# A change to a kernel

A Trainium2 kernel in Tile. Each change is traced through the code before it is run; then its result is given, and at the end why.

## The inputs

The reference program's inputs, by name, type and shape:

~~~text
x: float32 [16, 112, 256]
ctx_1024: float32 [16, 375, 256]
L0_xattn_Wq: float32 [256, 256]
L0_xattn_bq: float32 [256]
L0_xattn_Wk: float32 [256, 256]
L0_xattn_bk: float32 [256]
L0_xattn_Wv: float32 [256, 256]
L0_xattn_bv: float32 [256]
L0_ffn_w_router: float32 [256, 8]
L0_ffn_w_gating: float32 [256, 8]
L0_ffn_w_gate: float32 [8, 256, 1024]
L0_ffn_w_up: float32 [8, 256, 1024]
L0_ffn_w_down: float32 [8, 1024, 256]
~~~

## The kernel

This version passes the check below. Parts that the changes do not touch are left out, as marked.

~~~python
from contextlib import ExitStack
import concourse.bass as bass
import concourse.tile as tile
from concourse import mybir
from concourse.masks import make_identity
from concourse._compat import with_exitstack
F32 = mybir.dt.float32
FR = mybir.dt.float32r
AF = mybir.ActivationFunctionType
ALU = mybir.AluOpType
ET = mybir.EngineType
AX = mybir.AxisListType
PSUM = bass.MemoryType.PSUM
X_A11, X_A12, X_A22, X_S1, X_S2, X_S3, X_S4 = range(7)
W_B11, W_B22, W_B21, W_T1, W_T2, W_T3, W_T4 = range(7)
PROD = {
    1: (X_A11, W_B11),
    2: (X_A12, W_B21),
    3: (X_S4, W_B22),
    4: (X_A22, W_T4),
    5: (X_S1, W_T1),
    6: (X_S2, W_T2),
    7: (X_S3, W_T3),
}
class Line:
    LAG = {"PE": 0.2, "SP": 0.1}
    SECOND = 0.5
    def __init__(self, rings):
        self.ops = []
        self.writers = {}
        self.uses = {}
        self.rings = rings
        self.made = {r: [] for r in rings}
        self.home = {}
    def op(self, eng, cost, pri, emit, reads=(), writes=(), new=(), waits=(), kb=0, port=False):
        n = len(self.ops)
        if not isinstance(eng, tuple):
            eng, cost, go = (eng,), (cost,), emit
            emit = lambda e: go()
# ... lines 40 to 51 left out
    def run(self):
        ops = self.ops
        end, on, free = {}, {}, {}
        left = set(range(len(ops)))
        line = []
        wire = 2.0
        def gone(k):
            u = self.uses[k]
            return max(end[i] for i in u) if all(i in end for i in u) else None
        def room(ring, tag, now):
            r = self.rings[ring]
            made = self.made[ring]
            if isinstance(r, int):
                if len(made) < r:
                    return 0.0, len(made)
                t = gone(made[-r])
                return (None, None) if t is None else (t, len(made))
            best = (None, None)
            for name in r if tag is None else (tag if isinstance(tag, tuple) else (tag,)):
                last = [k for k in made if self.home[k] == name]
                t = gone(last[-1]) if last else 0.0
                if t is not None and (best[0] is None or max(t, now) <= best[0]):
                    best = (max(t, now), name)
            return best
        while left:
            ready = {}
            for n in left:
                engs, costs, pri, emit, deps, new, kb, port = ops[n]
                if any(d not in end for d in deps):
                    continue
                for e, cost in zip(engs, costs):
                    t = max(
                        (end[d] + (0.0 if on[d] == e else self.LAG.get(on[d], 0.1)) for d in deps), default=0.0
                    )
                    homes = {}
                    for ring, key, *tag in new:
                        r, home = room(ring, tag[0] if tag else None, max(t, free.get(e, 0.0)) - 0.1)
                        if r is None:
                            t = None
                            break
                        t = max(t, r + 0.1 if r else r)
                        homes[key] = home
                    if t is not None:
                        if port:
                            t = max(t, free.get("port", 0.0))
                        if e != engs[0]:
                            t += self.SECOND
                        ready.setdefault(e, []).append((t, pri, n, homes, cost))
            best = None
            for e, c in ready.items():
                at = max(free.get(e, 0.0), min(x[0] for x in c))
                x = min((x for x in c if x[0] <= at + 0.02), key=lambda x: (x[1], x[2]))
                if best is None or at < best[0]:
                    best = (at, e, x)
# ... lines 106 to 142 left out
):
    nc = tc.nc
    P = 128
    B, TQ, D = x.shape
    TK = cx.shape[1]
    E, _, FF = w_gate.shape
    KC = D // P
    NJ = FF // (2 * P)
    NT = B * TQ
    KT = 125
    NK = TK // KT
    G = 4
    GT = G * TQ
    NH = 2
    HT = NT // NH
    HB = B // NH
    N = HT // 2
    NTT = HT // P
    SCALE = 1.0 / 16.0
    EPS = 1e-5
    out_f = out.rearrange("b t d -> (b t) d")
    cpool = ctx.enter_context(tc.tile_pool(name="const", bufs=1))
    fpool = ctx.enter_context(tc.tile_pool(name="ffn", bufs=2))
    spool = ctx.enter_context(tc.tile_pool(name="small", bufs=3))
    pspool = ctx.enter_context(tc.tile_pool(name="ps", bufs=1, space=PSUM))
    ctx.enter_context(tc.manual_schedule(engines={ET.PE, ET.DVE, ET.Activation, ET.Pool}))
    V, GP = nc.vector, nc.gpsimd
    PASSES = ((0, 0), (0, 1), (1, 0))
    def f(t):
        return t.bitcast(F32)
    def psum(tag, name):
        return pspool.tile([P, 512], F32, tag=tag, name=name)
    def shaped(t, shape):
        n = 1
        for d in shape[1:]:
            n *= d
        v = t[: shape[0], :n]
        return v.rearrange("p (a b) -> p a b", a=shape[1]) if len(shape) == 3 else v
    BUFS = {"w": 8, "d": 4, "hhi": 4, "hlo": 4, "s": 11, "v1": 2, "raw": 3, "rawd": 2, "tt": 2, "y": 3}
    AHEAD = {"w": 32, "d": 16, "hhi": 48, "hlo": 32}
    def buf(tag, shape, name, dtype=F32):
        if tag in AHEAD:
            fpool.tile([P, AHEAD.pop(tag)], F32, tag=f"ahead_{tag}", name=f"ahead_{tag}", bufs=1)
        return fpool.tile(shape, dtype, tag=tag, name=name, bufs=BUFS[tag])
# ... lines 187 to 189 left out
    ident = cpool.tile([P, P], F32, name="ident")
    make_identity(nc, ident)
    nhalf = cpool.tile([P, G], F32, name="nhalf")
    nc.vector.memset(nhalf, -0.5)
    warm = cpool.tile([P, G], F32, name="warm")
    ones = cpool.tile([1, P], F32, name="ones")
    nc.vector.memset(ones, 1.0)
    xs_hi = [[cpool.tile([P, N], FR, name=f"xs_hi{h}{i}") for i in range(7)] for h in range(NH)]
    xs_lo = [[cpool.tile([P, N], FR, name=f"xs_lo{h}{i}") for i in range(7)] for h in range(NH)]
    pairs = [(h, b, min(2, NTT - 2 * b)) for h in range(NH) for b in range((NTT + 1) // 2)]
    accs = {(h, b): cpool.tile([P, n, D], F32, name=f"acc{h}{b}") for h, b, n in pairs}
    acc = [accs[h, b][:, i, :] for h, b, n in pairs for i in range(n)]
    cw = cpool.tile([P, NT // P, E], F32, name="cw")
    r_sb = cpool.tile([P, KC], F32, name="r_sb")
    bqk_b = cpool.tile([P, 1], F32, name="bqk_b")
    wr = cpool.tile([P, KC, 2 * E], F32, name="wr")
    WF = 2 * 7 * P
# ... lines 207 to 224 left out
    b_b = buf("rawd", [P, 2, D], "b_b")
    wv = buf("rawd", [P, KC, D], "wv")
    junk = acc[-1]
    bkb = buf("y", [P, D], "bkb").rearrange("p (k q) -> p k q", k=KC)
    def blocks_of_x(h, c0, c1):
        return [x1T[h][:, k, s * N + c0 : s * N + c1] for s in range(2) for k in range(KC)]
    def sum_x(h, i, c0=0, c1=N):
        a11, a12, a21, a22 = blocks_of_x(h, c0, c1)
        s1, s2, s3, s4 = (sx[:, k, c0:c1] for k in range(4))
        o, u, v, op = {
            X_S1: (s1, a21, a22, ALU.add), X_S2: (s2, s1, a11, ALU.subtract),
            X_S3: (s3, a11, a21, ALU.subtract), X_S4: (s4, a12, s2, ALU.subtract),
        }[i]
        nc.vector.tensor_tensor(o, u, v, op=op)
    def block_x(h, i, c0, c1):
        a11, a12, a21, a22 = blocks_of_x(h, c0, c1)
        blocks = {X_A11: a11, X_A12: a12, X_A22: a22}
        return blocks[i] if i in blocks else sx[:, i - X_S1, c0:c1]
    def split_hi(h, i, c0=0, c1=N):
        nc.scalar.copy(xs_hi[h][i][:, c0:c1], block_x(h, i, c0, c1))
    def split_lo(h, i, c0=0, c1=N):
        nc.gpsimd.tensor_sub(xs_lo[h][i][:, c0:c1], block_x(h, i, c0, c1), f(xs_hi[h][i][:, c0:c1]))
    steps = [(e, h, j, m) for e in range(E) for h in range(NH) for j in range(NJ) for m in range(2)]
    PER = 2 * NJ
    NW = E * PER
    wts = {}
    wds = {}
    raws = {}
    rawds = {}
    tts = {}
    def load_raw(k):
        e, i = divmod(k, PER)
        j, m = divmod(i, 2)
        fs = slice(2 * j * P, (2 * j + 2) * P)
        raw = buf("raw", [P, 4, P], f"raw{k}")
        nc.sync.dma_start(
            raw.rearrange("p (k s) f -> p k (s f)", k=KC),
            (w_gate, w_up)[m][e, :, fs].rearrange("(k p) f -> p k f", p=P),
        )
        raws[k] = raw
    def load_rawd(q):
        e, j = divmod(q, NJ)
        fs = slice(2 * j * P, (2 * j + 2) * P)
        rawds[q] = buf("rawd", [P, 2, D], f"rawd{q}")
        nc.sync.dma_start(rawds[q], w_down[e, fs, :].rearrange("(s p) d -> p s d", p=P))
    def load_t(k):
        b12, b11, b22, b21 = (raws[k][:, i, :] for i in range(4))
        tt = buf("tt", [P, 4, P], f"tt{k}")
        t1, t2, t3, t4 = (tt[:, i, :] for i in range(4))
        nc.gpsimd.tensor_sub(t1, b12, b11)
        nc.gpsimd.tensor_sub(t3, b22, b12)
        nc.gpsimd.tensor_sub(t2, b22, t1)
        nc.gpsimd.tensor_sub(t4, b21, t2)
        tts[k] = tt
    def wparts(k):
        return ((slice(0, 3), raws[k][:, 1:4]), (slice(3, 7), tts[k]))
    def load_hi(k, part):
        if k not in wts:
            t = buf("w", [P, 2, 7, P], f"w{k}", FR)
            wts[k] = (t[:, 0], t[:, 1])
        d, w = wparts(k)[part]
        nc.scalar.copy(wts[k][0][:, d], w)
    def load_lo(k, *parts):
        for part in parts or (0, 1):
            d, w = wparts(k)[part]
            nc.gpsimd.tensor_sub(wts[k][1][:, d], w, f(wts[k][0][:, d]))
    def load_d(q, *parts):
        for part in parts or (0, 1):
            if part == 0:
                t = buf("d", [P, 2, 2, D], f"wd{q}", FR)
                wds[q] = (t[:, 0], t[:, 1])
                nc.scalar.copy(t[:, 0], rawds[q])
            else:
                nc.gpsimd.tensor_sub(wds[q][1], rawds[q], f(wds[q][0]))
    todo = {}
    def plan(n, what, k):
        todo.setdefault((n, what), []).append(k)
    EARLY = 3
    for k in range(NW):
        e, i = divmod(k, PER)
        if e == 0:
            if i < EARLY:
                continue
            n = i - 2
            if i > EARLY:
                plan(n - 2, "raw", k)
        else:
            n = 2 * PER * (e - 1) + PER + (2, 4, 6, 7, 8, 10, 12, 13)[i]
            plan(n - 2, "raw", k)
        if k > EARLY:
            plan(n - 1, "t", k)
        plan(n, "hi", k)
        plan(n + 1, "lo", k)
    for q in range(E * NJ):
        e, j = divmod(q, NJ)
        if q == 0:
            continue
        n = 2 * j + 1 if e == 0 else 2 * PER * (e - 1) + PER + 2 * j + 7
        plan(n - 3, "rawd", q)
        plan(n, "d", q)
    def due(n, what, *more):
        for k in todo.pop((n, what), ()):
            {"raw": load_raw, "rawd": load_rawd, "t": load_t, "lo": load_lo, "d": load_d,
             "hi": load_hi}[what](k, *more)
    downs = []
    banks = {}
    done = {}
    def down_group():
        n, h, q, fi, t, hs, first, last = downs.pop(0)
        e = q // NJ
        if (h, e) not in banks:
            banks[(h, e)] = {}
        bk_ = banks[(h, e)]
        opening = t // 2 not in bk_
        if opening:
            gather(t // 2)
            bk_[t // 2] = psum(f"D{t // 2}", f"pd{h}_{e}_{t // 2}")
        pd = bk_[t // 2][:, (t % 2) * D : (t % 2 + 1) * D]
        for s, (a, w) in enumerate(PASSES):
            nc.tensor.matmul(
                pd, hs[a][:, t * P : (t + 1) * P], wds[q][w][:, fi, :],
                start=(opening and s == 0), stop=(last and s == 2), skip_group_check=True,
            )
        if last:
            done.setdefault(t // 2, []).append((h, e, t, pd))
    def gather(bank):
        if len(done.get(bank, ())) < min(2, NTT - 2 * bank):
            return
        for h, e, t, pd in done.pop(bank):
            tt = h * NTT + t
            nc.vector.scalar_tensor_tensor(
                acc[tt], pd, cw[:, tt, e : e + 1], acc[tt], op0=ALU.mult, op1=ALU.add
            )
        if e == E - 1:
            t0 = (h * NTT + 2 * bank) * P
            a = accs[h, bank]
            nc.sync.dma_start(
                out_f[t0 : t0 + a.shape[1] * P, :].rearrange("(t p) d -> p t d", p=P), a
            )
    def prod(n, ps, i, start, stop):
        e, h, j, m = steps[n]
        w_ = wts[e * PER + 2 * j + m]
        xi, wi = PROD[i]
        for s, (w, a) in enumerate(PASSES):
            nc.tensor.matmul(
                ps, w_[w][:, wi, :], (xs_hi, xs_lo)[a][h][xi],
                start=(start and s == 0), stop=(stop and s == 2), skip_group_check=True,
            )
    KEEP = 7
    def unwritten(d):
        n, _, _, fi, t = d[:5]
        halves = ((0,), (0, 1), (1,))[(t > 2) + (t > 3)]
        return n == newest[0] and any(f"hlo{T}{1 - fi}" in carry for T in halves)
    newest = [None]
    owed = [0]
    def fill(k, old_only=False):
        owed[0] += k
        while owed[0] and len(downs) > KEEP and not unwritten(downs[0]) and not (
            old_only and downs[0][0] == newest[0]
        ):
            down_group()
            owed[0] -= 1
        if len(downs) <= KEEP:
            owed[0] = 0
    sg = {}
    def tmp(tag, n):
        return buf(tag, [P, N], f"{tag}_{n}")
    def silu(n, blk, src, own=True):
        s = src if own else tmp("s", f"{n}s{blk[0]}")
        nc.scalar.activation(s, src, AF.Silu)
        sg[blk] = s
    carry = {}
    def finish(*names):
        for name in names:
            if name in carry:
                carry.pop(name)()
    def parts(hid, blk):
        T, F = blk
        return [t[:, T * N : (T + 1) * N] for t in hid[F]]
    def keep_hidden(hid, blk):
        hi, lo = parts(hid, blk)
        s = sg[blk]
        nc.scalar.copy(hi, s)
        carry["hlo%d%d" % blk] = lambda: nc.vector.tensor_sub(lo, s, f(hi))
    waiting = []
    def offer(n=1):
        while n and waiting:
            try:
                next(waiting[0])
                n -= 1
            except StopIteration:
                waiting.pop(0)
    def begin(n):
        for what in ("lo", "raw", "rawd", "t"):
            due(n, what)
        hi_now = todo.pop((n, "hi"), ())
        def hi(part):
            for k in hi_now:
                load_hi(k, part)
        hid = None
        if n % 2:
            hid = [
                (buf("hhi", [P, HT], f"hhi{n}_{F}", FR), buf("hlo", [P, HT], f"hlo{n}_{F}", FR)) for F in range(2)
            ]
        return hi, hid
    def leave(hid, blk):
        hi, lo = parts(hid, blk)
        s = sg[blk]
        carry["hhi%d%d" % blk] = lambda: nc.scalar.copy(hi, s)
        carry["hlo%d%d" % blk] = lambda: nc.vector.tensor_sub(lo, s, f(hi))
    def hide(blk, src):
        nc.vector.tensor_mul(sg[blk], sg[blk], src)
    def second_step():
        n = 1
        hi, hid = begin(n)
        pb, pc, pe = (psum(t, f"p{t}{n}")[:, :N] for t in "BCE")
        pa = e0["pa1"]
        offer()
        finish("silu01")
        prod(n, pb, 6, True, True)
        w16 = tmp("s", f"{n}w")
        nc.vector.tensor_add(w16, e0["v11"], pb)
        newest[0] = n
        offer()
        hi(0)
        prod(n, pc, 5, True, False)
        prod(n, pa, 2, False, True)
        hi(1)
        due(n, "d")
        prod(n, pe, 7, True, True)
        u3 = tmp("s", f"{n}u")
        nc.vector.tensor_add(u3, w16, pe)
        c22 = tmp("s", f"{n}c22")
        nc.vector.tensor_add(c22, u3, pc)
        prod(n, pb, 4, True, True)
        nc.vector.tensor_add(u3, u3, pb)
        hide((0, 0), pa)
        offer(2)
        keep_hidden(hid, (0, 0))
        prod(n, pc, 3, False, True)
        nc.vector.tensor_add(w16, w16, pc)
        hide((1, 1), c22)
        leave(hid, (1, 1))
        offer(2)
        hide((1, 0), u3)
        leave(hid, (1, 0))
        hide((0, 1), w16)
        leave(hid, (0, 1))
        queue_downs(n, hid)
    def step(n):
        e, h, j, m = steps[n]
        up = m == 1
        hi, hid = begin(n)
        pb, pc, pe = (psum(t, f"p{t}{n}")[:, :N] for t in "BCE")
        pa = psum("A", f"pA{n}")[:, :N]
        if up:
            gather(2)
            gather(3)
        offer()
        prod(n, pa, 1, True, False)
        nc.scalar.copy(pb, pa)
        offer()
        prod(n, pc, 5, True, False)
        p5 = tmp("v1", f"{n}p5")
        nc.scalar.copy(p5, pc)
        if up:
            newest[0] = n
        else:
            if n > 2:
                finish("hhi11", "hlo00", "hlo01")
            gather(0)
        fill(2, not up)
        prod(n, pb, 6, False, True)
        nc.scalar.copy(pe, pb)
        w16 = tmp("v1", f"{n}w")
        nc.vector.tensor_copy(w16, pb)
        if n == 2:
            hi(0)
        finish("hhi01", "hhi11", "hhi10")
        if n > 2:
            hi(0)
        offer()
        prod(n, pa, 2, False, True)
        if up:
            hide((0, 0), pa)
            hi(1)
            due(n, "d")
        else:
            silu(n, (0, 0), pa, False)
            hi(1)
        prod(n, pc, 3, False, True)
        c12 = tmp("s", f"{n}c12")
        nc.vector.tensor_add(c12, w16, pc)
        offer()
        fill(1, not up)
        prod(n, pe, 7, False, False)
        if up:
            keep_hidden(hid, (0, 0))
        else:
            silu(n, (0, 1), c12)
        c22 = tmp("s", f"{n}c22")
        nc.vector.tensor_add(c22, p5, pe)
        offer()
        if up:
            hide((0, 1), c12)
            keep_hidden(hid, (0, 1))
        else:
            finish("hlo00", "hlo01", "hlo11", "hlo10")
        fill(4, not up)
        if not up:
            gather(1)
        prod(n, pe, 4, False, True)
        if up:
            hide((1, 1), c22)
            leave(hid, (1, 1))
            hide((1, 0), pe)
            leave(hid, (1, 0))
            queue_downs(n, hid)
        else:
            silu(n, (1, 1), c22)
            silu(n, (1, 0), pe, False)
        offer()
    def queue_downs(n, hid):
        e, h, j, m = steps[n]
        order = [(0, t) for t in range(3)] + [(1, t) for t in range(NTT)] + [(0, t) for t in range(3, NTT)]
        seen = set()
        for F, t in order:
            last = j == NJ - 1 and t in seen
            seen.add(t)
            downs.append((n, h, e * NJ + j, 1 - F, t, hid[F], j == 0, last))
    BANKS = ("A", "B", "C", "E", "D0", "D1", "D2", "D3")
    line = Line({
        "bank": BANKS, "xg": 3, "ctx": 11, "xnT0": 1, "xnT1": 1, "qk0": 2, "qk1": 2, "ctT": 6, "p": 2,
        "pT": 3, "aT": 2, "x1": 3, "x1n": 2, "tt": 2, "raw": 3,
    })
    op = line.op
    banks_of = {}
    def copy_on(e, out, src):
        if e == "ACT":
            nc.scalar.copy(out, src)
        else:
            nc.vector.tensor_copy(out, src)
    EITHER = ("ACT", "DVE")
    def bank(key, shape):
        if key not in banks_of:
            name = "_".join(str(x) for x in key)
            banks_of[key] = psum(line.home[key], f"ps_{name}")
        return shaped(banks_of[key], shape)
    def own(bufs, key):
        return bufs[line.home[key] % len(bufs)]
    def many(name, *shape):
        return cpool.tile([P, *shape], F32, name=name)
    stx, mvx = many("stx", B, nc.vector.BN_STATS_DIM), many("mvx", B, nc.vector.BN_AGGR_DIM)
    st1, mv1 = many("st1", B, nc.vector.BN_STATS_DIM), many("mv1", B, nc.vector.BN_AGGR_DIM)
    rsx, nmx, rs1, nm1, cs = (many(n, B) for n in ("rsx", "nmx", "rs1", "nm1", "cs"))
    low, total = (many(n, B) for n in ("low", "total"))
    def load(pri, kb, emit, key, new=(), queue="SP"):
        op(queue, 0.45, pri, emit, writes=(key,), new=new, kb=kb)
    def row(queue, t, v):
        queue.dma_start(t[:1], v.rearrange("(o d) -> o d", o=1))
    def weight(queue, t, w):
        queue.dma_start(t, w.rearrange("(c p) d -> p c d", p=P))
    def load_router():
        nc.sync.dma_start(wr[:, :, :E], w_router.rearrange("(c p) e -> p c e", p=P))
        nc.sync.dma_start(wr[:, :, E:], w_gating.rearrange("(c p) e -> p c e", p=P))
    def load_x(g):
        nc.sync.dma_start(own(xg_b, ("xg", g)), x[g * G : (g + 1) * G].rearrange("b t d -> t b d"))
    def load_ctx(b):
        t = own(ctx_b, ("ctx", b))
        src = cx[b].rearrange("(p c) d -> p c d", c=NK)
        nc.sync.dma_start(t[:TQ], src[:TQ])
        nc.sync.dma_start(t[TQ:], src[TQ:])
    def load_x0(i):
        t = own(xg_b, ("xg", 0))
        nc.sync.dma_start(t[:, i : i + 2, :], x[i : i + 2].rearrange("b t d -> t b d"))
    def x_loaded(g):
        if g:
            op("SP", 0.45, 4 * g - 6, lambda: load_x(g), new=(("xg", ("xg", g)),), kb=448)
            return
        op("SP", 0.45, -22, lambda: load_x0(0), writes=("x0",), new=(("xg", ("xg", 0)),), kb=224)
        op("SP", 0.45, -22, lambda: load_x0(2), writes=(("xg", 0),), kb=224)
    def ctx_loaded(b):
        op("SP", 0.85, b - 3.5, lambda: load_ctx(b), new=(("ctx", ("ctx", b)),), kb=375)
    WARM = 7
    def idle():
        t = psum("A", "idle")
        for _ in range(WARM):
            nc.tensor.matmul(t, zero[:, :P], zero, start=True, stop=True)
    op("PE", 0.43 * WARM + 1.2, -50, idle)
    x_loaded(0)
    load(-19, 256, lambda: weight(nc.scalar, wn[:, 0], Wq), "wn0", queue="ACT")
    load(-18, 256, lambda: weight(nc.sync, wn[:, 1], Wk), "wn1")
    load(-17, 1, lambda: row(nc.scalar, b_b[:, 0], bq), "bq0", queue="ACT")
    load(-17, 1, lambda: row(nc.scalar, b_b[:, 1], bk), "bk0", queue="ACT")
    load(-17, 1, lambda: row(nc.scalar, bv_b, bv), "bv0", queue="ACT")
    op("ACT", 1.5, -16, lambda: nc.scalar.activation(warm, nhalf, AF.Exp), writes=("exp",))
    ctx_loaded(0)
    ctx_loaded(1)
    load(-1.9, 256, lambda: weight(nc.sync, wv, Wv), "wv")
    load(1.0, 16, load_router, "wr")
    for b in range(2, B):
        ctx_loaded(b)
    for g in range(1, B // G):
        x_loaded(g)
    def spread(name, t, pri):
        k = ("b", name)
        op("PE", 0.45, pri, lambda: nc.tensor.matmul(bank(k, [P, D]), ones, t[:1], start=True, stop=True),
           reads=(name + "0",), new=(("bank", k),))
        op("ACT", 0.38, pri, lambda: nc.scalar.copy(t, bank(k, [P, D])), reads=(k,), writes=(name,))
    spread("bk", b_b[:, 1], -15)
    spread("bq", b_b[:, 0], -14)
    spread("bv", bv_b, -13)
    def turn_bias():
        for j in range(KC):
            nc.tensor.transpose(bank(("bkb",), [P, D])[:, j * P : (j + 1) * P], b_b[:, 1, j * P : (j + 1) * P], ident)
    op("PE", 0.22, -12, turn_bias, reads=("bk",), new=(("bank", ("bkb",)),))
    op("ACT", 0.38, -5, lambda: nc.scalar.copy(bkb.rearrange("p k q -> p (k q)"), bank(("bkb",), [P, D])),
       reads=(("bkb",),), writes=("bkb",))
    def turned(s, j):
        k = ("w", s, j)
        def turn():
            for i in range(KC):
                nc.tensor.transpose(
                    bank(k, [P, D])[:, i * P : (i + 1) * P], wn[:, s, i, j * P : (j + 1) * P], ident
                )
        op("PE", 0.22, -10, turn, reads=(f"wn{s}",), new=(("bank", k),))
        op("ACT", 0.31, -10, lambda: nc.scalar.copy(wT[:, s, j, :], bank(k, [P, D])),
           reads=(k,), writes=(("wT", s, j),))
    def joined(i):
        k = ("m", i)
        def join():
            for j in range(KC):
                nc.tensor.matmul(
                    bank(k, [P, D]), wT[:, 0, j, i * P : (i + 1) * P], wT[:, 1, j, :],
                    start=(j == 0), stop=(j == KC - 1),
                )
        op("PE", 0.87, -9, join, reads=[("wT", s, j) for s in range(2) for j in range(KC)],
           new=(("bank", k),))
        op("ACT", 0.37, -9,
           lambda: nc.scalar.activation(m_sb[:, i, :], bank(k, [P, D]), AF.Copy, scale=SCALE),
           reads=(k,), writes=("m",))
    def dotted(u, v, out, key, *reads):
        def dot():
            nc.vector.tensor_tensor_reduce(
                out=junk, in0=u, in1=v, scale=SCALE, scalar=0.0, op0=ALU.mult, op1=ALU.add,
                accum_out=out,
            )
        op("DVE", 0.52, -4, dot, reads=reads, writes=(key,), port=True)
    def key_bias():
        for j in range(KC):
            nc.tensor.matmul(
                bank(("vb",), [P, D]), bkb[:, j, :], wT[:, 0, j, :],
                start=(j == 0), stop=(j == KC - 1),
            )
# ... lines 679 to 692 left out
    def group(g):
# ... lines 694 to 696 left out
        def stats(i):
            b = g * G + i
            nc.vector.bn_stats(stx[:TQ, b, :], xt()[:, i, :])
            nc.vector.bn_aggr(mvx[:TQ, b, :], stx[:TQ, b, :])
        for part in ((0, 1), (2, 3)) if g == 0 else (range(G),):
# ... lines 702 to 706 left out
            op("DVE", 0.18, pri,
               lambda of=of: nc.vector.tensor_scalar_add(rsx[:TQ, of], mvx[:TQ, of, 1], EPS),
               reads=(("st", *k),), writes=(("va", *k),))
            op("POOL", 0.55 + 0.165 * (len(part) - 1), pri,
               lambda of=of, n=len(part): nc.gpsimd.tensor_tensor(
                   rsx[:TQ, of], rsx[:TQ, of], nhalf[:TQ, :n], op=ALU.pow),
               reads=(("va", *k),), writes=(("rs", *k),))
# ... lines 714 to 717 left out
        def norm(i):
            if i % 2 == 0:
                xn_t[g, i // 2] = buf("tt", [TQ, 2, D], f"xn{g}_{i}")
            b = g * G + i
            if g == 0 and i % 2:
                nc.vector.tensor_scalar(
                    xn_t[g, i // 2][:, i % 2, :], xt()[:, i, :], mvx[:TQ, b, 0:1], rsx[:TQ, b : b + 1],
# ... lines 725 to 731 left out
        for i in range(G):
            key = ("xn", g, i // 2)
            by_dve = g == 0 and i % 2
            reads = [("nm", g, i), "x0" if g == 0 and i < 2 else ("xg", g)]
            if i % 2:
                reads.append(("xno", g, i // 2))
# ... lines 738 to 748 left out
        def turn(k):
            for i in range(G):
                nc.tensor.transpose(
                    bank(("xT", g, k), [P, GT])[:, i * TQ : (i + 1) * TQ],
                    xn_t[g, i // 2][:, i % 2, k * P : (k + 1) * P], ident[:TQ, :TQ],
                )
# ... lines 755 to 759 left out
        def project(m):
            for k in range(KC):
                nc.tensor.matmul(
                    bank(("qk", g, m, 0), [P, GT]), m_sb[:, k, m * P : (m + 1) * P], xnT_b[k],
                    start=(k == 0), stop=(k == KC - 1),
                )
# ... lines 766 to 773 left out
        def bias(i):
            b = g * G + i
            nc.vector.tensor_tensor_reduce(
                out=junk[:TQ], in0=xn_t[g, i // 2][:, i % 2, :], in1=v_b[:TQ], scale=1.0, scalar=0.0,
                op0=ALU.mult, op1=ALU.add, accum_out=cs[:TQ, b : b + 1],
            )
# ... lines 780 to 785 left out
    def batch(b):
        g, i = divmod(b, G)
        some = (BANKS[4:],) if b >= B - 2 else ()
        col = slice(b, b + 1)
        ct = lambda: own(ctx_b, ("ctx", b))
# ... lines 791 to 796 left out
        def turn(k):
            for c in range(NK):
                nc.tensor.transpose(
                    bank(("cT", b, k), [P, TK])[:, c * KT : (c + 1) * KT],
                    ct()[:, c, k * P : (k + 1) * P], ident[:KT, :KT],
                )
# ... lines 803 to 806 left out
        def score():
            for k in range(KC):
                nc.tensor.matmul(
                    bank(("sc", b), [TQ, TK]), own(qk_b[k], ("qk", g, k))[:, i * TQ : (i + 1) * TQ], ctT(k),
                    start=(k == 0), stop=(k == KC - 1),
                )
        op("PE", 1.33, b, score, reads=(("ctT", b, 0), ("ctT", b, 1), ("qk", g, 0), ("qk", g, 1)),
           new=(("bank", ("sc", b), *some),))
        op("DVE", 0.57, b,
           lambda: nc.vector.reduce_max(top(), bank(("sc", b), [TQ, TK]), axis=AX.X, negate=True),
# ... lines 817 to 825 left out
        def turn_p():
            for c in range(NK):
                nc.tensor.transpose(
                    bank(("pp", b), [KT, NK, TQ])[:, c, :], p()[:, c * KT : (c + 1) * KT], ident[:TQ, :TQ]
                )
        op("PE", 0.33, b, turn_p, reads=(("p", b),), new=(("bank", ("pp", b), *some),))
        op(EITHER, (0.45, 0.48), b, lambda e: copy_on(e, pT(), bank(("pp", b), [KT, NK, TQ])),
           reads=(("pp", b),), new=(("pT", ("pT", b)),))
        op("DVE", 0.16, b, lambda: nc.vector.reciprocal(total[:TQ, col], total[:TQ, col]),
           reads=(("p", b),), writes=(("rl", b),))
        def mix_ctx():
            for k in range(KC):
                for c in range(NK):
                    nc.tensor.matmul(
                        bank(("aa", b), [P, KC, TQ])[:, k, :], ct()[:, c, k * P : (k + 1) * P], pT()[:, c, :],
                        start=(c == 0), stop=(c == NK - 1),
                    )
        op("PE", 1.35, b, mix_ctx, reads=(("pT", b), ("ctx", b)), new=(("bank", ("aa", b), *some),))
        op(EITHER, (0.36, 0.4), b, lambda e: copy_on(e, aT()[:, 0], bank(("aa", b), [P, KC, TQ])),
           reads=(("aa", b),), new=(("aT", ("aT", b)),))
# ... lines 846 to 848 left out
        def project():
            for k in range(KC):
                for s, (a, w) in enumerate(PASSES):
                    nc.tensor.matmul(
                        bank(("po", b), [TQ, D]), aT()[:, a, k, :], (wv_hi, wv_lo)[w][:, k, :],
                        start=(k == 0 and s == 0), stop=(k == KC - 1 and s == 2),
                    )
        op("PE", 0.75, b, project, reads=(("aT", b), ("aTl", b), "wvb"), new=(("bank", ("po", b), *some),))
        op("DVE", 0.5, b,
           lambda: nc.vector.scalar_tensor_tensor(
# ... lines 859 to 861 left out
        def keep():
            t0 = b * TQ
            while t0 < (b + 1) * TQ:
                tt, p0 = divmod(t0, P)
                n = min(P - p0, (b + 1) * TQ - t0)
                nc.sync.dma_start(acc[tt][p0 : p0 + n, :], x1()[t0 - b * TQ : t0 - b * TQ + n, :])
                t0 += n
        op("SP", 0.9, b - 10, keep, reads=(("x1", b),), kb=112)
        def stats():
            nc.vector.bn_stats(st1[:TQ, b, :], x1())
            nc.vector.bn_aggr(mv1[:TQ, b, :], st1[:TQ, b, :])
            nc.vector.tensor_scalar_add(rs1[:TQ, col], mv1[:TQ, b, 1:2], EPS)
            nc.vector.tensor_scalar_mul(nm1[:TQ, col], mv1[:TQ, b, 0:1], -1.0)
# ... lines 875 to 879 left out
        def norm():
            t[0] = buf("y", [TQ, D], f"x1n{b}")
            nc.scalar.activation(
                t[0], x1(), AF.Identity, bias=nm1[:TQ, col], scale=rs1[:TQ, col]
            )
# ... lines 885 to 888 left out
        def turn_x1():
            for k in range(KC):
                nc.tensor.transpose(
                    bank(("xx", b), [P, KC, TQ])[:, k, :], t[0][:, k * P : (k + 1) * P], ident[:TQ, :TQ]
                )
        op("PE", 0.21, b, turn_x1, reads=(("x1n", b),), new=(("bank", ("xx", b), *some),))
        h, at = divmod(b, HB)
        op(EITHER, (0.36, 0.4), b,
# ... lines 897 to 903 left out
    lgs = [spool.tile([P, NTT, 2, E], F32, tag=f"lg{h}", name=f"lg{h}", bufs=1) for h in range(NH)]
    lmx = spool.tile([P, NTT, 2], F32, tag="lmx", name="lmx", bufs=1)
    lpr = spool.tile([P, NTT, E], F32, tag="lpr", name="lpr", bufs=1)
    lps = spool.tile([P, NTT], F32, tag="lps", name="lps", bufs=1)
    def route(h):
# ... lines 909 to 911 left out
        def logits(j):
            for k in range(KC):
                nc.tensor.matmul(
                    bank(key, [P, NTT, 2 * E])[:, j, :], x1T[h][:, k, j * P : (j + 1) * P], wr[:, k, :],
                    start=(k == 0), stop=(k == KC - 1),
                )
        for j in range(NTT):
            b0, b1 = j * P // TQ, (j * P + P - 1) // TQ
            op("PE", 0.46, pri, lambda j=j: logits(j),
               reads=["wr"] + [("x1T", h * HB + b) for b in range(b0, b1 + 1)] + ([key] if j else []),
               writes=((key,) if j else ()), new=(() if j else (("bank", key, *((BANKS[4:],) if h else ())),)))
        op("ACT", 0.26, pri,
           lambda: nc.scalar.copy(lg, bank(key, [P, NTT, 2 * E]).rearrange("p j (s e) -> p j s e", s=2)),
           reads=(key,), writes=(("l", h),))
        def shift():
            nc.vector.reduce_max(lmx, lg, axis=AX.X)
            nc.vector.tensor_sub(lg, lg, lmx.unsqueeze(3).to_broadcast([P, NTT, 2, E]))
        op("DVE", 0.9, pri, shift, reads=[("l", h)] + ([("cw", 0)] if h else []), writes=(("ls", h),))
        def exps():
            nc.scalar.activation(lg[:, :, 0, :], lg[:, :, 0, :], AF.Exp)
            nc.scalar.activation(lg[:, :, 1, :], lg[:, :, 1, :], AF.Exp, scale=10.0)
        op("ACT", 0.5, pri, exps, reads=(("ls", h),), writes=(("le", h), "exp"))
        def sums():
            nc.vector.reduce_sum(lmx, lg, axis=AX.X)
            nc.vector.reciprocal(lmx, lmx)
        def shares():
            nc.vector.tensor_mul(lg, lg, lmx.unsqueeze(3).to_broadcast([P, NTT, 2, E]))
            nc.vector.tensor_mul(lpr, lg[:, :, 0, :], lg[:, :, 1, :])
        def rest():
            nc.vector.reduce_sum(lps, lpr, axis=AX.X)
            nc.vector.tensor_scalar_add(lps, lps, 1e-9)
            nc.vector.reciprocal(lps, lps)
        def weights():
            nc.vector.tensor_mul(
                cw[:, h * NTT : (h + 1) * NTT, :], lpr, lps.unsqueeze(2).to_broadcast([P, NTT, E])
            )
        if h:
            tail.extend((sums, shares, rest, weights))
            return
        op("DVE", 0.5, pri + 12, sums, reads=(("le", h),), writes=(("w1", h),))
        op("DVE", 0.55, pri + 12, shares, reads=(("w1", h),), writes=(("w2", h),))
        op("DVE", 0.6, pri + 12, rest, reads=(("w2", h),), writes=(("w3", h),))
        op("DVE", 0.3, pri + 12, weights, reads=(("w3", h),), writes=(("cw", h),))
    def split(h, i, pri, *reads):
        op("ACT", 0.57, pri, lambda: split_hi(h, i), reads=reads, writes=(("xh", h, i),))
        op("POOL", 1.12, pri, lambda: split_lo(h, i), reads=(("xh", h, i),) + reads, writes=(("xs", h, i),))
    early = lambda h: [("x1T", h * HB + b) for b in range(HB // 2)]
    late = lambda h: [("x1T", h * HB + b) for b in range(HB // 2, HB)]
    route(0)
    for h in range(NH):
        for i in (X_A11, X_A12):
            split(h, i, (6.5, 28)[h], *early(h))
    for n, i in enumerate((X_S1, X_S2, X_S3, X_S4)):
        op("DVE", 0.63, 9.5 + 0.1 * n, lambda i=i: sum_x(0, i),
           reads=early(0) + late(0) + [("sx", k) for k in (X_S1, X_S2, X_S3, X_S4)[:n]], writes=(("sx", i),),
           port=True)
    for i in (X_S2, X_S1, X_S3, X_A22, X_S4):
        split(0, i, 10.5, *late(0), *([("sx", i)] if i != X_A22 else []))
    route(1)
    M = N // 2
    there = [("x1T", HB + b) for b in (0, 1, HB // 2, HB // 2 + 1)]
    SUMS = (X_S1, X_S2, X_S3, X_S4)
    for n, i in enumerate(SUMS):
        op("DVE", 0.36, 29 + 0.1 * n, lambda i=i: sum_x(1, i, 0, M),
           reads=there + [("sx1", k) for k in SUMS[:n]] + [("xs", 0, k) for k in SUMS], writes=(("sx1", i),),
           port=True)
    for i in (X_A22, X_S1, X_S2, X_S3, X_S4):
        of = there + ([("sx1", i)] if i != X_A22 else [])
        op("ACT", 0.37, 29, lambda i=i: split_hi(1, i, 0, M), reads=of, writes=(("xh1", i),))
        op("POOL", 0.62, 29, lambda i=i: split_lo(1, i, 0, M), reads=[("xh1", i)] + of, writes=(("xs1", i),))
    PLACES = {
        0: [("xg", 1), ("ctx", 9)], 1: [("xg", 2), ("ctx", 10)], 2: [("x1T", b) for b in range(HB)],
    }
    raw_of = {}
    for k in range(EARLY):
        pri = 11 + k
        op("SP", 0.45, pri - 3, lambda k=k: load_raw(k), new=(("raw", ("raw", k)),), kb=256)
        op("POOL", 1.9, pri, lambda k=k: load_t(k), reads=(("raw", k), ("xnd", B // G - 1)), new=(("tt", ("t", k)),))
        for part in range(2):
            op("ACT", (0.52, 0.63)[part], pri, lambda k=k, part=part: load_hi(k, part),
               reads=(("raw", k), ("t", k)) + ((("wh", k - 1 + part),) if k + part else ()), writes=(("wh", k),),
               waits=PLACES[k])
        for part in range(2):
            op("POOL", (1.02, 1.31)[part], pri, lambda k=k, part=part: load_lo(k, part),
               reads=(("wh", k), ("raw", k), ("t", k)), writes=(("w", k),))
    op("SP", 0.45, 11, lambda: load_raw(EARLY), new=(("raw", ("raw", EARLY)),), kb=256)
    op("POOL", 1.9, 29.5, lambda: load_t(EARLY), reads=(("raw", EARLY),), new=(("tt", ("t", EARLY)),))
    op("SP", 0.45, 9, lambda: load_rawd(0), writes=("rawd",), waits=("bq", "bk"), kb=256)
    op("ACT", 0.63, 13.5, lambda: load_d(0, 0), reads=("rawd",), writes=("d0h",), waits=("wn0", "wn1"))
    op("POOL", 1.3, 13.5, lambda: load_d(0, 1), reads=("rawd", "d0h"), writes=("d0",))
    e0 = {}
    def first(tag, i, start, stop):
        if tag not in e0:
            e0[tag] = bank(("first", tag), [P, N])
        prod(0, e0[tag], i, start, stop)
    def P1(tag, i, start, stop, reads=(), fresh=False):
        key = ("first", tag)
        xi = PROD[i][0]
        op("PE", 0.61, 30, lambda: first(tag, i, start, stop),
           reads=(("xs", 0, xi), ("w", 0)) + tuple(reads) + (() if fresh else (key,)),
           writes=(() if fresh else (key,)), new=((("bank", key, tag),) if fresh else ()))
    tail_s = [("ctT", b, k) for b in range(B - 3, B) for k in range(KC)]
    def v1_():
        e0["v1"] = tmp("v1", 0)
        nc.scalar.copy(e0["v1"], e0["A"])
    def add(out, u, v, *reads, waits=()):
        def go():
            if out not in e0:
                e0[out] = tmp("s", f"0{out}")
            nc.vector.tensor_add(e0[out], e0[u], e0[v])
        op("DVE", 0.63, 30, go, reads=reads, writes=((out, len(reads), v),), waits=waits)
        return (out, len(reads), v)
    P1("A", 1, True, False, fresh=True)
    op("ACT", 0.54, 30, v1_, reads=(("first", "A"),), writes=("v1",),
       waits=[("aT", B - 2), ("aTl", B - 2)])
    P1("B", 6, True, True, fresh=True)
    w16 = add("w", "v1", "B", "v1", ("first", "B"), waits=tail_s)
    P1("C", 5, True, False, fresh=True)
    P1("A", 2, False, True, reads=("v1",))
    def silu0():
        silu(0, (0, 0), e0["A"], False)
    op("ACT", 1.9, 30, silu0, reads=(("first", "A"), "exp", w16), writes=("silu0",))
    P1("E", 7, True, True, fresh=True)
    u3 = add("u", "w", "E", w16, ("first", "E"))
    c22 = add("c22", "u", "C", u3, ("first", "C"))
    P1("B", 4, True, True, reads=(w16,))
    c21 = add("c21", "u", "B", u3, ("first", "B"), c22)
    P1("C", 3, False, True, reads=(c22,))
    c12 = add("c12", "w", "C", u3, c21, ("first", "C"), c22)
    op("ACT", 0.58, 30, lambda: silu(0, (1, 1), e0["c22"]), reads=(c22, c21, "silu0"), writes=("silu11",))
    op("ACT", 0.58, 30, lambda: silu(0, (1, 0), e0["c21"]), reads=(c21, "silu11"), writes=("silu10",))
    def second():
        e0["pa1"] = bank(("second",), [P, N])
        prod(1, e0["pa1"], 1, True, False)
    def v1_second():
        e0["v11"] = tmp("v1", 1)
        nc.scalar.copy(e0["v11"], e0["pa1"])
    op("PE", 0.61, 31, second, reads=(("w", 1), ("xs", 0, X_A11)), new=(("bank", ("second",), BANKS[4:]),))
    line.uses["second",].append(None)
    op("ACT", 0.54, 31, v1_second, reads=(("second",), "v1"), writes=("v11",), waits=[("aT", B - 1), ("aTl", B - 1)])
    line.run()
    carry["silu01"] = lambda: silu(0, (0, 1), e0["c12"])
    for what in ("raw", "rawd"):
        due(0, what)
    def later(what, *blocks):
        return lambda: [what(1, i, M, N) for i in blocks]
    REST = {
        3: [later(sum_x, X_S1, X_S2), later(split_hi, X_A22, X_S1), later(split_lo, X_A22), later(sum_x, X_S3),
            later(split_hi, X_S2), later(sum_x, X_S4)],
        4: [later(split_lo, X_S1), later(split_hi, X_S3), later(split_lo, X_S2), later(split_hi, X_S4),
            later(split_lo, X_S3), later(split_lo, X_S4)],
        7: tail[:1], 8: tail[1:2], 9: tail[2:3], 10: tail[3:],
    }
    def parts_of(pieces):
        for piece in pieces:
            piece()
            yield
    for n in range(1, len(steps)):
        if n in REST:
            waiting.append(parts_of(REST[n]))
        step(n) if n > 1 else second_step()
        offer()
        assert not waiting
    KEEP = 0
    finish("hhi11", "hhi10", "hlo00", "hlo01", "hlo11", "hlo10")
    while downs:
        down_group()
        for bank_ in range(4):
            gather(bank_)
    assert not todo, todo
_INS = [
    "x", "ctx_1024", "L0_xattn_Wq", "L0_xattn_bq", "L0_xattn_Wk", "L0_xattn_bk", "L0_xattn_Wv",
    "L0_xattn_bv", "L0_ffn_w_router", "L0_ffn_w_gating", "L0_ffn_w_gate", "L0_ffn_w_up",
    "L0_ffn_w_down",
]
_OUTS = [((16, 112, 256), "float32")]
def kernel(**inputs):
    import numpy as _np
    import concourse.bacc as _bacc
    import concourse.tile as _tile
    from concourse import mybir as _mybir
    from concourse.bass_utils import run_bass_kernel_spmd as _run
    nc = _bacc.Bacc("TRN2", target_bir_lowering=False, num_devices=1)
    arrays, args = {}, []
    for name in _INS:
        a = _np.ascontiguousarray(inputs[name])
        arrays[f"in_{name}_dram"] = a
        args.append(
            nc.dram_tensor(
                f"in_{name}_dram", a.shape, _mybir.dt.from_np(a.dtype), kind="ExternalInput"
            ).ap()
        )
    for i, (shape, dtype) in enumerate(_OUTS):
        dt = _mybir.dt.from_np(_np.dtype(dtype))
        args.append(nc.dram_tensor(f"out_{i}_dram", shape, dt, kind="ExternalOutput").ap())
    with _tile.TileContext(nc) as tc:
        kernel_body(tc, *args)
    r = _run(nc, [arrays], core_ids=[0])
    got = tuple(r.results[0][f"out_{i}_dram"] for i in range(len(_OUTS)))
    return got[0]
~~~

## The check

Each version is built for the chip and then run in the instruction-level simulator with its race detector on. The run must end, and the outputs must be finite and agree with the reference within bounds. A version can fail by a data race, a semaphore race, a deadlock, NaN or inf, wrong values, a read of memory that it has not written, or a refusal by the build. The simulator fills memory that was never written with NaN and refuses most reads of bytes that still belong to an earlier tile. Tile gives a tile its slot at its first write; tiles of one tag take their slots in the order in which the code first writes them, while other ready work may be reordered; a deadlock over slots is found when the kernel is built. The race detector takes semaphore waits and drains, with what follows from them, as order. Queue order serves between TensorE's matmuls and transposes, except in the row-tile case below; on another engine it does not order a compute instruction's write after an earlier compute instruction's read, whatever the distance. It also counts as data races, when nothing orders them, two engines on one PSUM bank and 32-partition quadrant, reads included; two matmuls from different row tiles of one tiling mode into one bank and quadrant; and two Pool instructions in which different Q7 cores both read or both write the same 16 partitions, the cores being counted from each operand's start partition. A wait on an engine's compute instruction covers its earlier compute instructions. Most reads of SBUF or PSUM bytes last written under another tensor's name are refused, padding included.

## Change 1, to the kernel above

~~~diff
--- before.py
+++ after.py
@@ -347,15 +347,18 @@
             )
         if last:
             done.setdefault(t // 2, []).append((h, e, t, pd))
-    def gather(bank):
-        if len(done.get(bank, ())) < min(2, NTT - 2 * bank):
+    added = {}
+    def gather(bank, some=False):
+        size = min(2, NTT - 2 * bank)
+        if len(done.get(bank, ())) < (1 if some else size):
             return
         for h, e, t, pd in done.pop(bank):
             tt = h * NTT + t
             nc.vector.scalar_tensor_tensor(
                 acc[tt], pd, cw[:, tt, e : e + 1], acc[tt], op0=ALU.mult, op1=ALU.add
             )
-        if e == E - 1:
+            added[h, bank, e] = added.get((h, bank, e), 0) + 1
+        if e == E - 1 and added[h, bank, e] == size:
             t0 = (h * NTT + 2 * bank) * P
             a = accs[h, bank]
             nc.sync.dma_start(
@@ -475,8 +478,7 @@
         e, h, j, m = steps[n]
         up = m == 1
         hi, hid = begin(n)
-        pb, pc, pe = (psum(t, f"p{t}{n}")[:, :N] for t in "BCE")
-        pa = psum("A", f"pA{n}")[:, :N]
+        pa, pb, pc = (psum(t, f"p{t}{n}")[:, :N] for t in "ABC")
         if up:
             gather(2)
             gather(3)
@@ -487,14 +489,15 @@
         prod(n, pc, 5, True, False)
         p5 = tmp("v1", f"{n}p5")
         nc.scalar.copy(p5, pc)
+        finish("fourth")
         if up:
             newest[0] = n
         else:
             if n > 2:
                 finish("hhi11", "hlo00", "hlo01")
             gather(0)
-        fill(2, not up)
         prod(n, pb, 6, False, True)
+        pe = psum("E", f"pE{n}")[:, :N]
         nc.scalar.copy(pe, pb)
         w16 = tmp("v1", f"{n}w")
         nc.vector.tensor_copy(w16, pb)
@@ -516,7 +519,6 @@
         c12 = tmp("s", f"{n}c12")
         nc.vector.tensor_add(c12, w16, pc)
         offer()
-        fill(1, not up)
         prod(n, pe, 7, False, False)
         if up:
             keep_hidden(hid, (0, 0))
@@ -528,25 +530,29 @@
         if up:
             hide((0, 1), c12)
             keep_hidden(hid, (0, 1))
+            hide((1, 1), c22)
+            leave(hid, (1, 1))
+            queue_downs(n, hid)
         else:
             finish("hlo00", "hlo01", "hlo11", "hlo10")
-        fill(4, not up)
+            silu(n, (1, 1), c22)
+        fill(7, not up)
         if not up:
             gather(1)
-        prod(n, pe, 4, False, True)
-        if up:
-            hide((1, 1), c22)
-            leave(hid, (1, 1))
-            hide((1, 0), pe)
-            leave(hid, (1, 0))
-            queue_downs(n, hid)
-        else:
-            silu(n, (1, 1), c22)
-            silu(n, (1, 0), pe, False)
         offer()
+        def fourth():
+            prod(n, pe, 4, False, True)
+            if up:
+                hide((1, 0), pe)
+                leave(hid, (1, 0))
+            else:
+                silu(n, (1, 0), pe, False)
+        carry["fourth"] = fourth
     def queue_downs(n, hid):
         e, h, j, m = steps[n]
         order = [(0, t) for t in range(3)] + [(1, t) for t in range(NTT)] + [(0, t) for t in range(3, NTT)]
+        if n == len(steps) - 1:
+            order = [(F, t) for t in range(NTT) for F in range(2)]
         seen = set()
         for F, t in order:
             last = j == NJ - 1 and t in seen
@@ -1073,11 +1079,13 @@
         offer()
         assert not waiting
     KEEP = 0
-    finish("hhi11", "hhi10", "hlo00", "hlo01", "hlo11", "hlo10")
+    for _ in range(3):
+        down_group()
+    finish("fourth", "hhi11", "hhi10", "hlo00", "hlo01", "hlo11", "hlo10")
     while downs:
         down_group()
         for bank_ in range(4):
-            gather(bank_)
+            gather(bank_, True)
     assert not todo, todo
 _INS = [
     "x", "ctx_1024", "L0_xattn_Wq", "L0_xattn_bq", "L0_xattn_Wk", "L0_xattn_bk", "L0_xattn_Wv",
~~~

### Trace

1. The hunks in order.
   - `gather` gains `some` and a counter `added[h, bank, e]`. It touches `acc`, `cw`, banks D0..D3 and the output DMA.
   - In `step`, `psum` for A, B and C stays at the top, while the tile for bank E is made later.
   - `finish("fourth")` is added after the copy into `p5`, and `fill(2, ...)` goes. `pe` is made after `prod(n, pb, 6, ...)`.
   - `fill(1, ...)` goes.
   - The end of the step is rearranged. Block (1,1) and `queue_downs` come before one `fill(7, not up)`, and product 4 with block (1,0) becomes the closure `fourth` in `carry`.
   - `queue_downs` uses another order for the last step.
   - The tail runs three `down_group()` calls before `finish("fourth", "hhi11", ...)`, then calls `gather(bank_, True)`.

2. Sizes. B=16 and TQ=112 give NT=1792, HT=896, NTT=7, N=448. The tuple of eight offsets in the weight plan fits PER=8, so NJ=4 and there are 16 steps per expert. The last step is 16E-1, which is odd, so `up` is true.

3. Bank E. Could step n's `pe` take the bank before step n-1's `fourth` has used it? `finish("fourth")` traces `prod(n-1, pe, 4, ...)` and its reader (`hide` or `silu`) before `nc.scalar.copy(pe, pb)` makes the first write of the new tile. With one slot, the copy waits for that reader. In step 2 there is no "fourth" in `carry`, and `if name in carry` makes the call a no-op; `second_step` ends its own use of E. Bank E closes.

4. Written-bits in E. `prod(n, pe, 7, False, False)` adds onto a ScalarE seed, which the Trainium skill's PSUM page allows only where the bit is already set; ScalarE writes leave the bits alone. Step 1's `prod(n, pe, 7, True, True)` sets the bits for the 448 columns. The later matmuls into E have start=False, so nothing clears them. The deferred product 4 keeps that.

5. Weights for the deferred product. Tile w(k+8) takes the slot of w(k), and its `hi` is planned at 8+(2,4,6,7,8,10,12,13)[i], while w(i) is last used at step 8+i, now 9+i for product 4. For i=0 that is 10 against 9; for i=3, 15 against 12; for i=7, 21 against 16. Every reuse is traced later than the last read, also at i=0, since `hi(0)` in step 10 follows `fourth` of step 9, which ran at the start of that step or earlier in trace order. This closes.

6. The `s` tiles, 11 slots. A pair of steps makes s00, c12, c22, then s10 (now inside the next step), c12', c22'. The s10 of pair p is read last by `hlo10` in step n+2, and the eleventh tile after it is c22 of pair p+2, in step n+4. The others are shorter. `sg[(1,0)]` is set by the even step's `fourth` in n+1 and read by the odd step's `fourth` in n+2, before another can replace it. No fault there.

7. The queue of down groups. `queue_downs` adds 14 entries in each odd step.
   - Step 1: 14 queued, `newest` = 1.
   - Step 2: `fill(7, True)` finds `downs[0][0] == newest[0]`, pops nothing, and leaves `owed` = 7 because 14 > KEEP = 7.
   - Step 3: `newest` = 3, the queue reaches 28, `fill(7, False)` makes `owed` 14, and all 14 entries of step 1 go. 14 remain, all of step 3.
   - Middle pairs repeat this exactly, and in the last step 16E-1 as well: 14 entries remain, all its own.

8. Is `unwritten` fooled, since `hlo10` is not in `carry` until `fourth` has run? It would be for an entry of the newest step with F=0 and t>3, but step 7 shows that each odd step's `fill` stops exactly at the old entries. It is never reached there.

9. The `hhi` and `hlo` slots, 4 each, two tiles per odd step. Step n+4 reuses step n's. Where slots are reused, the reads of step n are all traced by the end of step n+2. The `wds` slots: q+4 loads at 15+2j, and the last reads of q are traced at 11+2j. Both close.

10. The tail. After the loop, what is in `carry`? In the last step, `keep_hidden(hid, (0, 0))` and `keep_hidden(hid, (0, 1))` write the `hi` halves at once but only store `carry["hlo%d%d" % blk] = lambda: nc.vector.tensor_sub(lo, s, f(hi))`. `leave(hid, (1, 1))` stores hhi11 and hlo11, and `carry["fourth"] = fourth` follows. In the last step the only finishes are "fourth" and `finish("hhi01", "hhi11", "hhi10")`, both before these are stored. So hlo00 and hlo01 are pending when the loop ends.

11. The next lines are `for _ in range(3): down_group()`. With the last step's order `[(F, t) for t in range(NTT) for F in range(2)]`, the entries popped are (0,0), (1,0), (0,1). `down_group` calls no `unwritten`; that test sits in `fill` alone. It issues `hs[a][:, t * P : (t + 1) * P]` for `PASSES = ((0, 0), (0, 1), (1, 0))`, and the third pass has a=1, the `hlo` tile. For (0,0) that is columns 0..127 of the last step's `hlo` F=0 tile.

12. Does anyone write these bytes earlier under that name? The `hlo` tiles are new ones from `begin(n)`, and their only writers are the four `hlo` lambdas. They run in `finish("fourth", ..., "hlo00", "hlo01", ...)`, after the three calls. In the passing code that finish stood before any tail `down_group`. So the third matmul reads a tile with no prior write, hence no slot of its own yet; the recorded dependency can only place the later `tensor_sub` after the read. The same holds for (1,0) on the F=1 tile.

13. The rest of the tail. With `some`, `gather` pops one finished half of a D bank while the other is still being summed; DVE reads and PE writes on one bank are ordered by Tile's bank-level tracking, which the language leaves to Tile. `added` reaches `size` once per (h, bank, e), so each output DMA is issued once, bank 3 with size 1. No further fault.

14. Weighing. The moved product, E tile, slots and queue close. The fault of steps 11 and 12 is met on every schedule: three groups of matmuls read `hlo` data before its only write. The forecast is a failure by reading memory never written under that tile; a build refusal of the slotless read is the nearest alternative.

Verdict before the run: it reads memory that it has not written, or goes out of bounds (chance of passing: 3 in 100).

### Result

The version read memory that it had not written, or went out of bounds.

~~~text
RuntimeError: Attempt to read data for sbuf tensor hlo127_0_10953 (id: 1272) accessed memory that's potentially conflicting with
  - hlo123_1_10678 (line 186, id: 1246)
~~~

## Trying a fix

Steps 11 and 12 found this fault. `hlo127_0` is the last step's F=0 tile, since 16E-1 = 127 for E=8; `hlo123_1`, made at line 186, is the earlier tile on those bytes. A repair can run hlo00 and hlo01 before the three groups.

~~~diff
--- before.py
+++ after.py
@@ -1080,4 +1080,5 @@
         assert not waiting
     KEEP = 0
+    finish("hlo00", "hlo01")
     for _ in range(3):
         down_group()
~~~

The three groups use t = 0 and 1, columns 0 to 255, inside the N = 448 columns that hlo00 and hlo01 write; `keep_hidden` has already written the matching hi halves. `fourth` stays behind the groups, and the later finish skips popped names. The other eleven groups follow all remaining writes. Slot order stays F=0, then F=1. The remaining risk is a race that the stopped run hid, perhaps in the half-bank gathers; it weighs little. Chance of passing: 90 in 100.

The patched version passed the check.

The run confirms that issuing `finish("hlo00", "hlo01")` before the three `down_group()` calls cures the fault; it does not show that each hunk of the change is sound alone, and the patched version was not run on a chip. `fourth` and the (1,0) and (1,1) closures stay behind those groups. Given up is only the issue of these groups ahead of two DVE subtractions; the third matmul of each group reads the result of one of them.

## Why change 1 failed

The rule is the check's: most reads of bytes that still belong to an earlier tile are refused, and this matmul's was. Before the change, the tail's `finish` stood ahead of every tail `down_group`, and inside a step only `fill` issued groups: in an even step `old_only` held the newest step's groups back, and in an odd step the new groups were queued after the last `fill`.

A chip would be harmed too (not run): by the code the matmul is traced before the only write and would multiply stale low parts.

The trace in hindsight. The forecast was right, and by the true cause. Steps 7, 11 and 12 decided it, and they hold: 14 groups left after the last step, all its own, then three of them issued ahead of the `hlo` closures. In step 6 the sentence "The others are shorter" is false: the even step's `c22`, which becomes block (1,1), is made before s10 and read by `hlo11` in the same step n+2. Its eleventh successor also comes only in step n+4, so the conclusion of the step stands. The result settles the doubt in step 14 between a build refusal and a refused read: the build let the read through and the simulator refused it. The failing run did not reach the group on the F=1 tile; the patched version ran it after its write.

To carry over. When a drain of a work queue is moved ahead of the call that runs postponed writes, count which entries are at the head at that moment, from the order of queueing and filling in each step, and check that the writes of their operands have been issued.
